# A change to a kernel

A Trainium2 kernel in Tile. Each change is traced through the code before it is run; then its result is given, and at the end why.

## The inputs

From the reference program:

~~~python
kernel_name = 'mk_cond_resid_d2_seqx_r2_c85c95'
~~~

The reference program's inputs, by name, type and shape:

~~~text
x: float32 [8, 512, 512]
cond_1024: float32 [8, 512]
L0_cond_base_layer: float32 [512, 512]
L0_cond_w1: float32 [512, 512]
L0_cond_b1: float32 [512]
L0_cond_w2: float32 [512, 8192]
L0_cond_b2: float32 [8192]
L0_cond_ln_g: float32 [512]
L0_cond_ln_b: float32 [512]
L1_cond_router_W: float32 [1024, 8]
L1_cond_router_bias: float32 [8]
L1_cond_w1: float32 [512, 1024]
L1_cond_w3: float32 [512, 1024]
L1_cond_w2: float32 [1024, 512]
L1_cond_W1e: float32 [8, 512, 512]
L1_cond_W2e: float32 [8, 512, 512]
~~~

## The kernel

This version passes the check below. Lines that stand in the diff are not repeated here, as marked.

~~~python
from contextlib import ExitStack
import concourse.bass as bass
import concourse.tile as tile
from concourse import mybir
from concourse.masks import make_identity
from concourse._compat import with_exitstack
F32 = mybir.dt.float32
F16 = mybir.dt.float16
I32 = mybir.dt.int32
U32 = mybir.dt.uint32
AF = mybir.ActivationFunctionType
ALU = mybir.AluOpType
AX = mybir.AxisListType
P = 128
D = 512
NB = 8
NT = 32
NE = 8
# ... lines 19 to 25 stand in the diff
SXA = 64.0
SH = 64.0
SW = 1024.0
SZ = 4.0
SG = 0.25
PASSES = ((0, 0), (0, 1), (1, 0))
@with_exitstack
def cond_resid_kernel(
    ctx: ExitStack,
    tc: tile.TileContext,
    x: bass.AP,
    cond: bass.AP,
    base_layer: bass.AP,
    c_w1: bass.AP,
    c_b1: bass.AP,
    c_w2: bass.AP,
    c_b2: bass.AP,
    ln_g: bass.AP,
    ln_b: bass.AP,
    router_W: bass.AP,
    router_bias: bass.AP,
    s_w1: bass.AP,
    s_w3: bass.AP,
    s_w2: bass.AP,
    W1e: bass.AP,
    W2e: bass.AP,
    out: bass.AP,
):
    nc = tc.nc
    PSUM = bass.MemoryType.PSUM
    xf = x.flatten_outer_dims()
    cst = ctx.enter_context(tc.tile_pool(name="cst", bufs=1, side="left"))
# ... lines 58 to 65 stand in the diff
    def split(hi, lo, src, scale):
        nc.scalar.activation(hi, src, AF.Copy, scale=scale)
        nc.vector.scalar_tensor_tensor(lo, src, scale, hi, op0=ALU.mult, op1=ALU.subtract)
    identF = cst.tile([P, P], F32, name="identF")
    make_identity(nc, identF)
    identH = cst.tile([P, P], F16, name="identH")
    nc.vector.tensor_copy(identH, identF)
    iotaF = cst.tile([P, P], F32, name="iotaF")
    iotaH = cst.tile([P, P], F16, name="iotaH")
    tokF = cst.tile([P, NT], F32, name="tokF")
    ones = cst.tile([P, P], F16, name="ones")
    nc.vector.memset(ones, 1.0)
    tri = cst.tile([P, P], F16, name="tri")
    nc.gpsimd.affine_select(
        out=tri, in_=ones, compare_op=ALU.is_gt, fill=0.0, base=0, pattern=[[1, P]], channel_multiplier=-1
    )
    bias8 = cst.tile([P, NE], F32, name="bias8")
    s_all = cst.tile([P, NT, NE], F32, name="s_all")
    idf = cst.tile([P, NT, 2], F32, name="idf")
    r16 = cst.tile([P, 4, 16], F16, name="r16")
    tb = cst.tile([P, NB, NE], F32, name="tb")
    sl = cst.tile([P, 2, NT], U32, name="sl")
# ... lines 88 to 105 stand in the diff
        nc.vector.tensor_copy(iotaF, iotaI)
        nc.vector.tensor_copy(iotaH, iotaI)
        tokI = p12.tile([P, NT], I32, tag="sz", bufs=2, name="tokI")
        nc.gpsimd.iota(tokI, pattern=[[P, NT]], base=-2048, channel_multiplier=1)
# ... lines 110 to 116 stand in the diff
        rwsb = p12.tile([P, 8, NE], F32, name="rwsb")
        b2sb = p12.tile([P, 2, 4, RANK], F32, name="b2sb")
        with nc.allow_non_contiguous_dma(reason="small vectors"):
# ... lines 120 to 126 stand in the diff
            for i in range(2):
                c = 2 * h + i
                nc.vector.scalar_tensor_tensor(
                    st[:, i, c * P : (c + 1) * P],
                    identF,
                    2.0,
                    st[:, i, c * P : (c + 1) * P],
                    op0=ALU.mult,
                    op1=ALU.add,
                )
# ... lines 137 to 163 stand in the diff
                    )
                    n += 1
        def base_block(b):
            for t in range(4):
                po = bank(("p1", "p3")[t % 2], 1, f"pb{b}_{t}")
                base_mm(po, b, t, True)
                nc.scalar.activation(y0_of(b, t), po, AF.Copy, scale=1.0 / (SX * SBASE))
        x_block(0)
        stats = p12.tile([NB, 6], F32, name="stats")
        nc.vector.bn_stats(stats, cond_sb)
        mv = p12.tile([NB, 2], F32, name="mv")
        nc.vector.bn_aggr(mv, stats)
        ve = p12.tile([NB, 1], F32, name="ve")
        nc.vector.tensor_scalar_add(ve, mv[:, 1:2], LN_EPS)
        rec = p12.tile([NB, 1], F32, name="rec")
        nc.vector.reciprocal(rec, ve)
        rs0 = p12.tile([NB, 1], F32, name="rs0")
        nc.scalar.activation(rs0, rec, AF.Sqrt)
        tn = p12.tile([NB, 1], F32, name="tn")
        nc.vector.tensor_mul(tn, rs0, rs0)
        nc.vector.tensor_mul(tn, tn, ve)
        nc.vector.tensor_scalar(tn, tn, -0.5, 1.5, op0=ALU.mult, op1=ALU.add)
        rs = p12.tile([NB, 1], F32, name="rs")
        nc.vector.tensor_mul(rs, rs0, tn)
        ae = p12.tile([NB, D], F32, tag="x2", bufs=2, name="ae")
        nc.vector.tensor_scalar(ae, cond_sb, mv[:, 0:1], rs, op0=ALU.subtract, op1=ALU.mult)
        nc.vector.tensor_mul(ae, ae, gb[:, 0, :])
        nc.vector.tensor_add(ae, ae, gb[:, 1, :])
        cT = p12.tile([P, 2, 4, NB], F32, name="cT")
        pct = bank("py", 4, "pct", (P, 2, 4, NB))
        for i, src in enumerate((ae, cond_sb)):
            for c in range(4):
                nc.tensor.transpose(pct[:, i, c, :], src[:, c * P : (c + 1) * P], identF[:NB, :NB])
# ... lines 197 to 203 stand in the diff
            for i in range(2):
                for c in range(4):
                    nc.tensor.matmul(
                        pht[:, 2 * h + i, :],
                        st[:, c, i * P : (i + 1) * P],
                        cT[:, 0, c, :],
                        start=(c == 0),
                        stop=(c == 3),
                    )
        hF = p12.tile([P, 4, NB], F32, name="hF")
        for j in range(4):
            nc.scalar.activation(hF[:, j, :], pht[:, j, :], AF.Gelu, bias=b1sb[:, j : j + 1])
        h16 = p12.tile([P, 4, 16], F16, name="h16")
        split(h16[:, :, 0:8], h16[:, :, 8:16], hF, SH)
        with nc.allow_non_contiguous_dma(reason="small vectors"):
            nc.sync.dma_start(rwsb, router_W.rearrange("(c p) e -> p c e", p=P))
            nc.sync.dma_start(b2sb, c_b2.rearrange("(a c p r) -> p a c r", a=2, p=P, r=RANK))
        nc.sync.dma_start(bias8, router_bias[None, :].to_broadcast([P, NE]))
        split(r16[:, :, 0:8], r16[:, :, 8:16], rwsb[:, 0:4, :], SW)
        ptl = bank("py", 4, "ptl", (NB, NE))
        for c in range(4):
            nc.tensor.matmul(
                ptl, cT[:, 1, c, :], rwsb[:, 4 + c, :], start=(c == 0), stop=(c == 3)
            )
        tl = p12.tile([NB, NE], F32, name="tl")
        nc.vector.tensor_copy(tl, ptl)
        tld = p12.tile([NB, NB, NE], F32, name="tld")
        nc.vector.tensor_tensor(
            tld,
            tl[:, None, :].to_broadcast([NB, NB, NE]),
            identF[:NB, :NB, None].to_broadcast([NB, NB, NE]),
            op=ALU.mult,
        )
        ones8 = p12.tile([NB, P], F32, name="ones8")
        nc.vector.memset(ones8, 1.0)
        ptb = bank("py", 4, "ptb", (P, NB, NE))
        nc.tensor.matmul(ptb, ones8, tld, start=True, stop=True)
        nc.vector.tensor_copy(tb, ptb)
# ... lines 242 to 257 stand in the diff
                    nc.tensor.matmul(
                        pxw[a][:, ch, r, :],
                        wh[:, hw, :].rearrange("p (d r) -> p r d", r=RANK)[:, r, :],
                        h16[:, kc, :],
                        start=(ch == 0 and kc == 0 and r == 0 and hw == 0),
                        stop=(ch == 3 and kc == 3 and r == RANK - 1 and hw == 1),
                        skip_group_check=True,
                    )
        def w2_end(a):
            xr = p12.tile([P, 4 * RANK, NB], F32, tag="x2", bufs=2, name=f"xr{a}")
            nc.vector.tensor_reduce(
                xr, pxw[a].rearrange("p c r (h b) -> p (c r) b h", h=2), AX.X, ALU.add
            )
            nc.vector.scalar_tensor_tensor(
                xab[a],
                xr,
                1.0 / (SH * SW),
                b2sb[:, a].rearrange("p c r -> p (c r)")[:, :, None].to_broadcast([P, 4 * RANK, NB]),
                op0=ALU.mult,
                op1=ALU.add,
            )
            v = xab[a].rearrange("p (c r) b -> p b c r", c=4)
            dst = (xap, xbp)[a]
            hi = dst[:, :, :, 0:8]
            nc.scalar.activation(hi, v, AF.Copy, scale=SXA)
            lo = dst[:, :, :, 8:16] if a == 0 else dst[:, :, :, 64:72]
            for c in range(4):
                nc.vector.scalar_tensor_tensor(
                    lo[:, :, c], v[:, :, c], SXA, hi[:, :, c], op0=ALU.mult, op1=ALU.subtract
                )
            if a == 0:
                for g in (32, 64):
                    nc.vector.tensor_copy(dst[:, :, :, g : g + 16], dst[:, :, :, 0:16])
            else:
                for g in (8, 32, 40):
                    nc.vector.tensor_copy(dst[:, :, :, g : g + 8], hi)
                nc.vector.tensor_copy(dst[:, :, :, 72:80], lo)
                for b in range(NB):
                    pt = bank("tr", 2, f"xbtp{b}", (96, 4, P), F16)
                    for c in range(4):
# ... lines 298 to 305 stand in the diff
                    if n == 15:
                        w2_end(0)
                    if n == 31:
                        w2_end(1)
            base_block(b)
        def lowrank_z(b):
            pz = bank("py", 4, f"pz{b}", (96, 512))
            n = 0
# ... lines 314 to 320 stand in the diff
            k = SZ / (SX * SXA)
            nc.scalar.activation(sz, pz, AF.Copy, scale=k)
            nc.vector.scalar_tensor_tensor(
                sz[32:64, :], pz[32:64, :], k, sz[32:64, :], op0=ALU.mult, op1=ALU.subtract
            )
            return sz
        def l0_block(b, fused):
            sz = lowrank_z(b)
            prt = bank("py", 4, f"prt{b}", (P, 4, 16))
            for t in range(4):
                po = bank(("p1", "p3")[t % 2], 1, f"pl{b}_{t}")
                if fused:
                    base_mm(po, b, t, False)
# ... lines 334 to 367 stand in the diff
                lg,
                1.0 / SW,
                tb[:, b : b + 1, :].to_broadcast([P, 4, NE]),
# ... lines 371 to 390 stand in the diff
                split(dst[:, 0, c, :], dst[:, 1, c, :], st, SW)
            else:
                f = 2 * (n - 8)
                sv = st.rearrange("p (f o) -> p f o", f=2)
                nc.sync.dma_start(
# ... lines 396 to 410 stand in the diff
        return p3.tile(list(shape), dtype, tag=tag, bufs=bufs, name=name)
    def dispatch():
        A = wtile("hT", 3, "dA", (P, 2, 256))
        B = wtile("hT", 3, "dB", (P, 2, 256))
# ... lines 415 to 420 stand in the diff
            nc.vector.tensor_tensor(
                te(C[:, k, :]),
                iotaF[:, None, 0:NE].to_broadcast([P, NT, NE]),
                idf[:, :, k : k + 1].to_broadcast([P, NT, NE]),
                op=ALU.is_equal,
            )
        nc.vector.tensor_add(C[:, 2, :], C[:, 0, :], C[:, 1, :])
        pd = bank("tr", 2, "pd", (P, 2, 256))
        nc.tensor.matmul(pd[:, 0, :], tri, C[:, 2, :], start=True, stop=True)
        nc.tensor.matmul(pd[:, 1, :], ones, C[:, 2, :], start=True, stop=True)
        nc.vector.tensor_copy(et(cn), te(pd[:, 1, :]).rearrange("p t e -> p e t"))
        nc.vector.tensor_tensor_scan(sc, cn, cn, 0.0, op0=ALU.add, op1=ALU.max)
        d8 = cst.tile([P, 6, NE], F32, name="d8")
        send, ne, nt, tinc, adj = (d8[:, i, :] for i in range(5))
        nc.vector.tensor_copy(send, et(sc)[:, :, NT - 1])
        nc.vector.tensor_copy(ne[:, 0:1], send[:, 0:1])
        nc.vector.tensor_tensor(ne[:, 1:], send[:, 1:], send[:, : NE - 1], op=ALU.subtract)
        n8 = cst.tile([P, NE], I32, name="n8")
        nc.vector.tensor_scalar_add(n8, ne, 127.0)
        nc.vector.tensor_single_scalar(n8, n8, 7, op=ALU.logical_shift_right)
        nc.vector.tensor_copy(nt, n8)
        nc.vector.tensor_tensor_scan(tinc, nt, nt, 0.0, op0=ALU.add, op1=ALU.max)
        nc.vector.tensor_tensor(adj, tinc, nt, op=ALU.subtract)
        nc.vector.scalar_tensor_tensor(adj, adj, 128.0, ne, op0=ALU.mult, op1=ALU.add)
        nc.vector.tensor_tensor(adj, adj, send, op=ALU.subtract)
        nc.vector.tensor_tensor(sc, sc, cn, op=ALU.subtract)
        nc.vector.tensor_tensor(
            et(sc), et(sc), adj[:, :, None].to_broadcast([P, NE, NT]), op=ALU.add
        )
# ... lines 450 to 456 stand in the diff
        for k in range(2):
            nc.vector.tensor_tensor(tmp, slm, C[:, k, :], op=ALU.mult)
            nc.vector.tensor_reduce(slf[:, k, :], te(tmp), AX.X, ALU.add)
        nc.vector.tensor_copy(sl, slf)
        nc.vector.tensor_single_scalar(qr[:, 0], sl, 7, op=ALU.logical_shift_right)
        nc.vector.tensor_single_scalar(qr[:, 1], sl, 127, op=ALU.bitwise_and)
        nc.vector.tensor_copy(qrf, qr)
        cmp = (
            B[0:1].rearrange("p a b -> p (a b)").bitcast(F16)[:, : NSLOT * NE]
        ).rearrange("p (j e) -> p j e", e=NE)
        nc.vector.tensor_tensor(
            cmp,
            iotaF[0:1, 0:NSLOT, None].to_broadcast([1, NSLOT, NE]),
            tinc[0:1, None, :].to_broadcast([1, NSLOT, NE]),
            op=ALU.is_ge,
        )
        ef = C[0:1, 3, :].bitcast(F32)[:, :NSLOT]
        nc.vector.tensor_reduce(ef, cmp, AX.X, ALU.add)
        nc.vector.tensor_scalar_min(eidx, ef, float(NE - 1))
# ... lines 476 to 484 stand in the diff
                    qrf[:, 0, k, t : t + 1],
                    tokF[:, t : t + 1],
                    op0=ALU.is_equal,
                    op1=ALU.mult,
                )
                nc.tensor.matmul(
                    pa, rt, qt, start=(t == 0 and k == 0), stop=(t == NT - 1 and k == 1)
                )
        nc.vector.tensor_scalar_add(ids, pa, 2048.0)
        for k in range(2):
            nc.vector.tensor_tensor(
                tmp, s_all.rearrange("p t e -> p (t e)"), C[:, k, :], op=ALU.mult
            )
            nc.vector.tensor_reduce(sk[:, k, :], te(tmp), AX.X, ALU.add)
        nc.vector.tensor_add(den[:, 0], sk[:, 0], sk[:, 1])
        nc.vector.tensor_scalar_add(den[:, 1], den[:, 0], 1e-9)
        nc.vector.reciprocal(den[:, 2], den[:, 1])
        nc.vector.tensor_single_scalar(den[:, 1], den[:, 0], 1e-9, op=ALU.is_gt)
        nc.vector.tensor_scalar(den[:, 3], den[:, 1], -0.5, 0.5, op0=ALU.mult, op1=ALU.add)
        nc.vector.tensor_mul(den[:, 2], den[:, 2], den[:, 1])
        for k in range(2):
# ... lines 506 to 620 stand in the diff
            for hx, hw in PASSES:
                nc.tensor.matmul(
                    po,
                    lhs[:, hx, c, :],
                    w[:, bass.ds(ev, 1), hw, c, :].rearrange("p a o -> p (a o)"),
                    start=(n == 0),
# ... lines 627 to 677 stand in the diff
    "L0_cond_base_layer",
    "L0_cond_w1",
    "L0_cond_b1",
    "L0_cond_w2",
    "L0_cond_b2",
    "L0_cond_ln_g",
    "L0_cond_ln_b",
    "L1_cond_router_W",
    "L1_cond_router_bias",
    "L1_cond_w1",
    "L1_cond_w3",
    "L1_cond_w2",
    "L1_cond_W1e",
    "L1_cond_W2e",
]
_OUTS = [((NT * P, D), "float32")]
def kernel(**inputs):
    import numpy as _np
    import concourse.bacc as _bacc
    import concourse.tile as _tile
    from concourse import mybir as _mybir
    from concourse.bass_utils import run_bass_kernel_spmd as _run
    nc = _bacc.Bacc("TRN2", target_bir_lowering=False, num_devices=1)
    arrays, args = {}, []
    for name in _INS:
        a = _np.ascontiguousarray(inputs[name])
        arrays[f"in_{name}_dram"] = a
        args.append(
            nc.dram_tensor(
                f"in_{name}_dram", a.shape, _mybir.dt.from_np(a.dtype), kind="ExternalInput"
            ).ap()
        )
    for i, (shape, dtype) in enumerate(_OUTS):
        dt = _mybir.dt.from_np(_np.dtype(dtype))
        args.append(nc.dram_tensor(f"out_{i}_dram", shape, dt, kind="ExternalOutput").ap())
    with _tile.TileContext(nc) as tc:
        cond_resid_kernel(tc, *args)
    r = _run(nc, [arrays], core_ids=[0])
    return r.results[0]["out_0_dram"].reshape(NB, NT * P // NB, D)
~~~

## The check

Each version is built for the chip and then run in the instruction-level simulator with its race detector on. The run must end, and the outputs must be finite and agree with the reference within bounds. A version can fail by a data race, a semaphore race, a deadlock, NaN or inf, wrong values, a read of memory that it has not written, or a refusal by the build. The simulator fills memory that was never written with NaN and refuses most reads of bytes that still belong to an earlier tile. Tile gives a tile its slot at its first write; tiles of one tag take their slots in the order in which the code first writes them, while other ready work may be reordered; a deadlock over slots is found when the kernel is built.

## Change 1, to the kernel above

~~~diff
--- before.py
+++ after.py
@@ -19,7 +19,8 @@
 HS = 1024
 RANK = 8
 NSLOT = 71
-NPRE = 6
+PRE = (0, 5, 3, 4, 1)
+POST = (2, 6, 7)
 LN_EPS = 1e-5
 SX = 16.0
 SBASE = 16.0
@@ -58,8 +59,8 @@
     big = ctx.enter_context(tc.tile_pool(name="big", bufs=1, side="left"))
     dram = ctx.enter_context(tc.tile_pool(name="dram", bufs=1, space=bass.MemoryType.DRAM))
     ps = ctx.enter_context(tc.tile_pool(name="ps", bufs=1, space=PSUM))
-    x2d = dram.tile([NT * P, D], F32, name="x2d")
-    bd = dram.tile([NPRE * 4 * P, D], F32, name="bd")
+    x2d = dram.tile([NT * P, 2 * D], F16, name="x2d")
+    bd = dram.tile([NB * 4 * P, D], F32, name="bd")
     yd = dram.tile([NSLOT * P, D], F32, name="yd")
     def bank(tag, bufs, name, shape=(P, 512), dtype=F32):
         return ps.tile(list(shape), dtype, tag=tag, bufs=bufs, name=name)
@@ -88,18 +89,79 @@
     gate = cst.tile([P, 2, NT], F32, name="gate")
     ids = cst.tile([P, NSLOT], U32, name="ids")
     eidx = cst.tile([1, NSLOT], I32, name="eidx")
-    xt = big.tile([P, NB, 2, 4, D], F16, name="xt")
+    xt = big.tile([P, NB, 4, 2, 4, P], F16, name="xt")
     ws1 = big.tile([P, 2, 4, HS], F16, name="ws1")
     ws3 = big.tile([P, 2, 4, HS], F16, name="ws3")
     ws2 = big.tile([P, 2, 8, D], F16, name="ws2")
+    wk = ctx.enter_context(tc.tile_pool(name="wk", bufs=1, side="left", reuse_waits="tile"))
+    w2e = xt.rearrange("p e t h c m -> p e (t h c m)").rearrange("p e (h c o) -> p e h c o", h=2, c=4)
+    w2st = ws1.rearrange("p a c n -> p (a c n)").bitcast(F32).rearrange("p (n w) -> p n w", n=4)
+    w2hl = ws3.rearrange("p a c n -> p (a c n)").rearrange("p (n h w) -> p n h w", n=4, h=2)
+    ws2v = ws2.rearrange("p a f o -> p (a f o)")
+    xbp = ws2v[:, 0 : NB * 4 * 96].rearrange("p (b c m) -> p b c m", b=NB, c=4)
+    y0a = ws2v[:, 4096:8192].bitcast(F32).rearrange("p (t o) -> p t o", t=4)
+    def transposed(dst, src):
+        nc.sync.dma_start_transpose(dst, src)
+    def stile(tag, bufs, name, shape=(P, D), dtype=F32):
+        return wk.tile(list(shape), dtype, tag=tag, bufs=bufs, name=name)
+    def shared_block(b, xsrc, finish, slot):
+        py = [bank("py", 4, f"py{b}_{t}") for t in range(4)]
+        def second(f, a):
+            for t in range(4):
+                for i, (ha, hw) in enumerate(PASSES):
+                    nc.tensor.matmul(
+                        py[t],
+                        a[:, ha, t * P : (t + 1) * P],
+                        ws2[:, hw, f, :],
+                        start=(f == 0 and i == 0),
+                        stop=(f == 7 and i == 2),
+                    )
+        prev = None
+        for f in range(8):
+            p1 = bank("p1", 1, f"p1_{b}_{f}")
+            p3_ = bank("p3", 1, f"p3_{b}_{f}")
+            for pp, w in ((p1, ws1), (p3_, ws3)):
+                n = 0
+                for c in range(4):
+                    for hw, hx in PASSES:
+                        nc.tensor.matmul(
+                            pp,
+                            w[:, hw, c, f * P : (f + 1) * P],
+                            xsrc[:, :, hx, c, :],
+                            start=(n == 0),
+                            stop=(n == 11),
+                        )
+                        n += 1
+            s = stile("s", 2, f"s{b}_{f}")
+            nc.scalar.activation(s, p1, AF.Silu, scale=1.0 / SW)
+            nc.vector.tensor_tensor(s, p3_, s, op=ALU.mult)
+            a = stile("aT", 2, f"a{b}_{f}", (P, 2, D), F16)
+            split(a[:, 0, :], a[:, 1, :], s, SG / SW)
+            if prev is not None:
+                second(*prev)
+            prev = (f, a)
+            slot()
+        second(*prev)
+        for t in range(4):
+            finish(b, t, py[t])
+    KS = 1.0 / (SG * SW * 3.0)
+    def finish_pre(b, t, py):
+        r0 = b * 512 + t * P
+        xh = stile("fxh", 2, f"fxh{b}_{t}", (P, 2, D), F16)
+        nc.sync.dma_start(xh.rearrange("p h c -> p (h c)"), x2d[r0 : r0 + P, :])
+        acc = stile("facc", 1, f"facc{b}_{t}")
+        nc.vector.scalar_tensor_tensor(acc, py, KS, xh[:, 0, :], op0=ALU.mult, op1=ALU.add)
+        nc.vector.tensor_tensor(acc, acc, xh[:, 1, :], op=ALU.add)
+        nc.sync.dma_start(bd[r0 : r0 + P, :], acc)
     with ExitStack() as c12:
         p12 = c12.enter_context(tc.tile_pool(name="p12", bufs=1, side="right", reuse_waits="tile"))
-        y0r = p12.tile([P, 3, 4, D], F32, name="y0r")
+        y0r = p12.tile([P, 2, 4, D], F32, name="y0r")
         def y0_of(b, t):
+            if b == 0:
+                return y0a[:, t, :]
             if b < 3:
-                return y0r[:, b, t, :]
-            slot = {3: 6, 4: 7}[b]
-            v = xt[:, slot].rearrange("p a b c -> p (a b c)").bitcast(F32)
+                return y0r[:, b - 1, t, :]
+            v = xt[:, b + 3].rearrange("p t h c m -> p (t h c m)").bitcast(F32)
             return v[:, t * D : (t + 1) * D]
         iotaI = p12.tile([P, P], I32, tag="sz", bufs=2, name="iotaI")
         nc.gpsimd.iota(iotaI, pattern=[[1, P]], base=0, channel_multiplier=0)
@@ -110,7 +172,7 @@
         nc.vector.tensor_copy(tokF, tokI)
         cond_sb = p12.tile([NB, D], F32, tag="x2", bufs=2, name="cond_sb")
         nc.sync.dma_start(cond_sb, cond)
-        gb = p12.tile([NB, 2, D], F32, tag="xs", bufs=2, name="gb")
+        gb = p12.tile([NB, 2, D], F32, tag="stg", bufs=3, name="gb")
         nc.sync.dma_start(gb[:, 0, :], ln_g[None, :].to_broadcast([NB, D]))
         nc.sync.dma_start(gb[:, 1, :], ln_b[None, :].to_broadcast([NB, D]))
         b1sb = p12.tile([P, 4], F32, name="b1sb")
@@ -120,7 +182,7 @@
             nc.sync.dma_start(b1sb, c_b1.rearrange("(c p) -> p c", p=P))
         bw = p12.tile([P, 2, 4, D], F16, name="bw")
         for h in range(2):
-            st = p12.tile([P, 2, D], F32, tag="stg", bufs=2, name=f"bst{h}")
+            st = p12.tile([P, 2, D], F32, tag="stg", bufs=3, name=f"bst{h}")
             nc.sync.dma_start(
                 st, base_layer[h * 256 : (h + 1) * 256, :].rearrange("(c p) o -> p c o", p=P)
             )
@@ -137,27 +199,22 @@
             split(bw[:, 0, 2 * h : 2 * h + 2, :], bw[:, 1, 2 * h : 2 * h + 2, :], st, SBASE)
         def x_block(b):
             for h in range(2):
-                xs = p12.tile([P, 2, D], F32, tag="xs", bufs=2, name=f"xs{b}_{h}")
+                xs = p12.tile([P, 2, D], F32, tag="stg", bufs=3, name=f"xs{b}_{h}")
                 r0 = b * 512 + h * 256
                 nc.sync.dma_start(xs, xf[r0 : r0 + 256, :].rearrange("(t p) c -> p t c", p=P))
-                for i in range(2):
-                    t = 2 * h + i
-                    pt = bank("tr", 2, f"xp{b}_{t}", (P, 4, P))
-                    for c in range(4):
-                        nc.tensor.transpose(pt[:, c, :], xs[:, i, c * P : (c + 1) * P], identF)
-                    split(
-                        xt[:, b, 0, :, t * P : (t + 1) * P],
-                        xt[:, b, 1, :, t * P : (t + 1) * P],
-                        pt,
-                        SX,
-                    )
+                xh = p12.tile([P, 2, 2, D], F16, tag="xh", bufs=2, name=f"xh{b}_{h}")
+                split(xh[:, :, 0, :], xh[:, :, 1, :], xs, SX)
+                transposed(
+                    xt[:, b, 2 * h : 2 * h + 2].rearrange("p t h c m -> p (t h c) m"),
+                    xh.rearrange("p t h c -> p (t h c)"),
+                )
         def base_mm(po, b, t, stop):
             n = 0
             for c in range(4):
                 for hx, hb in PASSES:
                     nc.tensor.matmul(
                         po,
-                        xt[:, b, hx, c, t * P : (t + 1) * P],
+                        xt[:, b, t, hx, c, :],
                         bw[:, hb, c, :],
                         start=(n == 0),
                         stop=(stop and n == 11),
@@ -197,7 +254,7 @@
         nc.vector.tensor_copy(cT, pct)
         pht = bank("py", 4, "pht", (P, 4, NB))
         for h in range(2):
-            st = p12.tile([P, 4, 256], F32, tag="stg", bufs=2, name=f"w1st{h}")
+            st = p12.tile([P, 4, 256], F32, tag="stg", bufs=3, name=f"w1st{h}")
             nc.sync.dma_start(
                 st, c_w1[:, h * 256 : (h + 1) * 256].rearrange("(c p) j -> p c j", p=P)
             )
@@ -242,16 +299,14 @@
         pxw = [bank("py", 4, f"pxw{a}", (P, 4, RANK, 16)) for a in range(2)]
         xab = [p12.tile([P, 4 * RANK, NB], F32, tag="sz", bufs=2, name=f"xab{a}") for a in range(2)]
         xap = p12.tile([P, NB, 4, 96], F16, name="xap")
-        xbp = p12.tile([P, NB, 4, 96], F16, name="xbp")
         nc.gpsimd.memset(xap.rearrange("p b c m -> p (b c m)").bitcast(F32), 0.0)
         nc.gpsimd.memset(xbp.rearrange("p b c m -> p (b c m)").bitcast(F32), 0.0)
         xbt = p12.tile([96, NB, D], F16, name="xbt")
         def w2_piece(n):
             a, ch, kc = n // 16, (n // 4) % 4, n % 4
-            st = p12.tile([P, 1024], F32, tag="stg", bufs=2, name=f"w2st{n}")
+            st, wh = w2st[:, n % 4, :], w2hl[:, n % 4]
             c0 = a * 4096 + ch * 1024
             nc.sync.dma_start(st, c_w2[kc * P : (kc + 1) * P, c0 : c0 + 1024])
-            wh = p12.tile([P, 2, 1024], F16, tag="w2h", bufs=2, name=f"w2h{n}")
             split(wh[:, 0, :], wh[:, 1, :], st, SW)
             for r in range(RANK):
                 for hw in range(2):
@@ -298,8 +353,7 @@
                         nc.tensor.transpose(pt[:, c, :], xbp[:, b, c, :], identH)
                     nc.vector.tensor_copy(xbt[:, b, :], pt.rearrange("p c o -> p (c o)"))
         for b in range(5):
-            if b:
-                x_block(b)
+            x_block(b + 1)
             for n in range(8 * b - 1 if b else 0, 8 * b + 7):
                 if n < 32:
                     w2_piece(n)
@@ -314,7 +368,7 @@
             for c in range(4):
                 for hx in range(2):
                     nc.tensor.matmul(
-                        pz, xap[:, b, c, :], xt[:, b, hx, c, :], start=(n == 0), stop=(n == 7)
+                        pz, xap[:, b, c, :], xt[:, b, :, hx, c, :], start=(n == 0), stop=(n == 7)
                     )
                     n += 1
             sz = p12.tile([96, 512], F16, tag="sz", bufs=2, name=f"sz{b}")
@@ -334,34 +388,29 @@
                 nc.tensor.matmul(
                     po, sz[:, t * P : (t + 1) * P], xbt[:, b, :], start=not fused, stop=True
                 )
-                x2 = p12.tile([P, D], F32, tag="x2", bufs=2, name=f"x2_{b}_{t}")
+                xh = p12.tile([P, 2, D], F16, tag="x2h", bufs=3, name=f"x2h{b}_{t}")
                 if fused:
-                    nc.scalar.activation(x2, po, AF.Copy, scale=1.0 / (SX * SBASE))
+                    split(xh[:, 0, :], xh[:, 1, :], po, 1.0 / (SX * SBASE))
                 else:
+                    x2 = p12.tile([P, D], F32, tag="x2", bufs=2, name=f"x2_{b}_{t}")
                     nc.vector.scalar_tensor_tensor(
                         x2, po, 1.0 / (SZ * SXA), y0_of(b, t), op0=ALU.mult, op1=ALU.add
                     )
+                    split(xh[:, 0, :], xh[:, 1, :], x2, 1.0)
                 r0 = b * 512 + t * P
-                nc.sync.dma_start(x2d[r0 : r0 + P, :], x2)
-                pt = bank("tr", 2, f"x2p{b}_{t}", (P, 4, P))
-                for c in range(4):
-                    nc.tensor.transpose(pt[:, c, :], x2[:, c * P : (c + 1) * P], identF)
-                split(
-                    xt[:, b, 0, :, t * P : (t + 1) * P],
-                    xt[:, b, 1, :, t * P : (t + 1) * P],
-                    pt,
-                    1.0,
-                )
+                xh = xh.rearrange("p h c -> p (h c)")
+                transposed(xt[:, b, t].rearrange("p h c m -> p (h c) m"), xh)
+                nc.sync.dma_start(x2d[r0 : r0 + P, :], xh)
                 for c in range(4):
                     for hx in range(2):
                         nc.tensor.matmul(
                             prt[:, t, :],
-                            xt[:, b, hx, c, t * P : (t + 1) * P],
+                            xt[:, b, t, hx, c, :],
                             r16[:, c, :],
                             start=(c == 0 and hx == 0),
                             stop=(c == 3 and hx == 1),
                         )
-            lg = p12.tile([P, 4, NE], F32, tag="lg", bufs=2, name=f"lg{b}")
+            lg = s_all[:, 4 * b : 4 * b + 4, :]
             nc.vector.tensor_reduce(lg, prt.rearrange("p t (h e) -> p t e h", h=2), AX.X, ALU.add)
             nc.vector.scalar_tensor_tensor(
                 lg,
@@ -371,20 +420,8 @@
                 op0=ALU.mult,
                 op1=ALU.add,
             )
-            sb = s_all[:, 4 * b : 4 * b + 4, :]
-            nc.scalar.activation(sb, lg, AF.Sigmoid)
-            sel = p12.tile([P, 4, NE], F32, tag="sel", bufs=2, name=f"sel{b}")
-            nc.vector.tensor_tensor(
-                sel, sb, bias8[:, None, :].to_broadcast([P, 4, NE]), op=ALU.add
-            )
-            for t in range(4):
-                mx = p12.tile([P, 8], F32, tag="mx", bufs=2, name=f"mx{b}_{t}")
-                nc.vector.max(mx, sel[:, t, :])
-                ix = p12.tile([P, 8], U32, tag="ix", bufs=2, name=f"ix{b}_{t}")
-                nc.vector.max_index(ix, mx, sel[:, t, :])
-                nc.vector.tensor_copy(idf[:, 4 * b + t, :], ix[:, 0:2])
         def load_shared(n):
-            st = p12.tile([P, 1024], F32, tag="stg", bufs=2, name=f"wst{n}")
+            st = p12.tile([P, 1024], F32, tag="stg", bufs=3, name=f"wst{n}")
             if n < 8:
                 w, dst, c = (s_w1, ws1, n) if n < 4 else (s_w3, ws3, n - 4)
                 nc.sync.dma_start(st, w[c * P : (c + 1) * P, :])
@@ -396,15 +433,20 @@
                     sv, s_w2[f * P : (f + 2) * P, :].rearrange("(f p) o -> p f o", p=P)
                 )
                 split(ws2[:, 0, f : f + 2, :], ws2[:, 1, f : f + 2, :], sv, SW)
-        for i, (b, fused) in enumerate(
-            ((0, 0), (5, 1), (3, 0), (4, 0), (6, 1), (1, 0), (7, 1), (2, 0))
-        ):
-            if fused:
+        for i, (b, fused) in enumerate(((0, 0), (5, 1), (3, 0), (4, 0), (6, 1), (7, 1))):
+            if b > 5:
                 x_block(b)
             l0_block(b, fused)
-            for n in range(2 * i, 2 * i + 2):
+            for n in range(3 * i, 3 * i + 3):
                 if n < 12:
                     load_shared(n)
+        later = [(1, 0), (2, 0)]
+        def slot0():
+            if slot0.n in (0, 3):
+                l0_block(*later.pop(0))
+            slot0.n += 1
+        slot0.n = 0
+        shared_block(PRE[0], xt[:, PRE[0]], finish_pre, slot0)
     p3 = ctx.enter_context(tc.tile_pool(name="p3", bufs=1, side="right", reuse_waits="tile"))
     w1t = p3.tile([P, NE, 2, 4, D], F16, name="w1t")
     def wtile(tag, bufs, name, shape=(P, D), dtype=F32):
@@ -415,6 +457,17 @@
         C = wtile("hT", 3, "dC", (P, 4, 256), F16)
         cn, sc = A[:, 0, :], A[:, 1, :]
         slm, tmp = B[:, 0, :], B[:, 1, :]
+        nc.scalar.activation(s_all, s_all, AF.Sigmoid)
+        sel = A[:, 0, :].rearrange("p (t e) -> p t e", e=NE)
+        nc.vector.tensor_tensor(
+            sel, s_all, bias8[:, None, :].to_broadcast([P, NT, NE]), op=ALU.add
+        )
+        mx = A[:, 1, :].rearrange("p (t e) -> p t e", e=NE)
+        ix = B[:, 0, :].rearrange("p (t e) -> p t e", e=NE).bitcast(U32)
+        for t in range(NT):
+            nc.vector.max(mx[:, t, :], sel[:, t, :])
+            nc.vector.max_index(ix[:, t, :], mx[:, t, :], sel[:, t, :])
+        nc.vector.tensor_copy(idf, ix[:, :, 0:2])
         te = lambda a: a.rearrange("p (t e) -> p t e", e=NE)
         et = lambda a: a.rearrange("p (e t) -> p e t", t=NT)
         for k in range(2):
@@ -450,7 +503,8 @@
         nc.vector.tensor_tensor(
             te(slm), te(pd[:, 0, :]), et(sc).rearrange("p e t -> p t e"), op=ALU.add
         )
-        E = wtile("hT", 3, "dE", (P, 8, 2, NT))
+        E = wtile("hh", 2, "dE", (P, 8, 2, NT))
+        RQ = wtile("hh", 2, "dRQ", (P, 4, 256), F16)
         slf, sk = E[:, 0], E[:, 1]
         qrf, den = E[:, 2:4], E[:, 4:6].rearrange("p a b t -> p (a b) t")
         qr = E[:, 6:8].bitcast(U32)
@@ -476,9 +530,9 @@
         pa = bank("tr", 2, "pa", (P, NSLOT))
         for t in range(NT):
             for k in range(2):
-                rt = cst.tile([P, P], F16, tag="rt", bufs=2, name=f"rt{t}_{k}")
+                rq = RQ[:, (2 * t + k) % 4]
+                rt, qt = rq[:, 0:P], rq[:, P : P + NSLOT]
                 nc.vector.tensor_scalar(rt, iotaH, qrf[:, 1, k, t : t + 1], None, op0=ALU.is_equal)
-                qt = cst.tile([P, NSLOT], F16, tag="qt", bufs=2, name=f"qt{t}_{k}")
                 nc.vector.tensor_scalar(
                     qt,
                     iotaH[:, 0:NSLOT],
@@ -506,115 +560,33 @@
             nc.vector.tensor_mul(gate[:, k, :], sk[:, k, :], den[:, 2])
             nc.vector.tensor_add(gate[:, k, :], gate[:, k, :], den[:, 3])
         nc.vector.tensor_scalar_mul(gate, gate, 1.0 / 3.0)
-    def shared_block(b, xsrc, finish, slot):
-        py = [bank("py", 4, f"py{b}_{t}") for t in range(4)]
-        def second(f, a):
-            for t in range(4):
-                for i, (ha, hw) in enumerate(PASSES):
-                    nc.tensor.matmul(
-                        py[t],
-                        a[:, ha, t * P : (t + 1) * P],
-                        ws2[:, hw, f, :],
-                        start=(f == 0 and i == 0),
-                        stop=(f == 7 and i == 2),
-                    )
-        prev = None
-        for f in range(8):
-            p1 = bank("p1", 1, f"p1_{b}_{f}")
-            p3_ = bank("p3", 1, f"p3_{b}_{f}")
-            for pp, w in ((p1, ws1), (p3_, ws3)):
-                n = 0
-                for c in range(4):
-                    for hw, hx in PASSES:
-                        nc.tensor.matmul(
-                            pp,
-                            w[:, hw, c, f * P : (f + 1) * P],
-                            xsrc[:, hx, c, :],
-                            start=(n == 0),
-                            stop=(n == 11),
-                        )
-                        n += 1
-            s = wtile("s", 2, f"s{b}_{f}")
-            nc.scalar.activation(s, p1, AF.Silu, scale=1.0 / SW)
-            nc.vector.tensor_tensor(s, p3_, s, op=ALU.mult)
-            a = wtile("aT", 2, f"a{b}_{f}", (P, 2, D), F16)
-            split(a[:, 0, :], a[:, 1, :], s, SG / SW)
-            if prev is not None:
-                second(*prev)
-            prev = (f, a)
-            slot()
-        second(*prev)
-        for t in range(4):
-            finish(b, t, py[t])
-    KS = 1.0 / (SG * SW * 3.0)
-    def finish_pre(b, t, py):
-        r0 = b * 512 + t * P
-        x2 = wtile("x2", 2, f"fx{b}_{t}")
-        nc.sync.dma_start(x2, x2d[r0 : r0 + P, :])
-        nc.vector.scalar_tensor_tensor(x2, py, KS, x2, op0=ALU.mult, op1=ALU.add)
-        nc.sync.dma_start(bd[r0 : r0 + P, :], x2)
-    def gather_y(n):
-        ys = []
-        for k in range(2):
-            y = wtile("stg", 3, f"yg{n}_{k}")
-            nc.gpsimd.indirect_dma_start(
-                out=y,
-                out_offset=None,
-                in_=yd,
-                in_offset=bass.IndirectOffsetOnAxis(ap=sl[:, k, n : n + 1], axis=0),
-            )
-            ys.append(y)
-        return ys
-    def combine(n, acc, ys):
-        for k in range(2):
-            nc.vector.scalar_tensor_tensor(
-                acc, ys[k], gate[:, k, n : n + 1], acc, op0=ALU.mult, op1=ALU.add
-            )
-        nc.sync.dma_start(out[n * P : (n + 1) * P, :], acc)
-    def combine_pre(n):
-        acc = wtile("hT", 3, f"acc{n}")
-        nc.sync.dma_start(acc, bd[n * P : (n + 1) * P, :])
-        combine(n, acc, gather_y(n))
-    def finish_post(b, t, py):
-        n = b * 4 + t
-        x2 = wtile("x2", 2, f"fx{b}_{t}")
-        nc.sync.dma_start(x2, x2d[n * P : (n + 1) * P, :])
-        nc.vector.scalar_tensor_tensor(x2, py, KS, x2, op0=ALU.mult, op1=ALU.add)
-        combine(n, x2, gather_y(n))
     def load_expert(src, dst, e, c):
-        st = wtile("stg", 3, f"est{e}_{c}")
+        st = wtile("hT", 3, f"est{e}_{c}")
         nc.sync.dma_start(st, src[e, c * P : (c + 1) * P, :])
         split(dst[:, e, 0, c, :], dst[:, e, 1, c, :], st, SW)
     dispatch()
     loads = [(W1e, w1t, e, c) for e in range(NE) for c in range(4)]
-    loads += [(W2e, xt, e, c) for e in (6, 7) for c in range(4)]
-    for b in range(NPRE):
-        state = {"n": 0}
+    loads += [(W2e, w2e, e, c) for e in POST + PRE[:1] for c in range(4)]
+    for b in PRE[1:]:
         def slot():
-            state["n"] += 1
-            for _ in range(2 if b else 1):
+            for _ in range(2):
                 if loads:
                     load_expert(*loads.pop(0))
         shared_block(b, xt[:, b], finish_pre, slot)
-        loads += [(W2e, xt, b, c) for c in range(4)]
+        loads += [(W2e, w2e, b, c) for c in range(4)]
     while loads:
         load_expert(*loads.pop(0))
     def ex_gather(j):
-        xg = wtile("stg", 3, f"xg{j}")
+        xg = stile("fxh", 2, f"xg{j}", (P, 2 * D), F16)
         nc.gpsimd.indirect_dma_start(
             out=xg,
             out_offset=None,
             in_=x2d,
             in_offset=bass.IndirectOffsetOnAxis(ap=ids[:, j : j + 1], axis=0),
         )
-        return xg
-    def transpose_split(src, tag, bufs, name):
-        pt = bank("tr", 2, name + "p", (P, 4, P))
-        for c in range(4):
-            nc.tensor.transpose(pt[:, c, :], src[:, c * P : (c + 1) * P], identF)
-        dst = wtile(tag, bufs, name, (P, 2, 4, P), F16)
-        split(dst[:, 0], dst[:, 1], pt, 1.0)
-        return dst
+        xT = stile("aT", 2, f"xgt{j}", (P, 2, 4, P), F16)
+        transposed(xT.rearrange("p h c m -> p (h c) m"), xg)
+        return xT
     def ex_mm(po, lhs, w, ev):
         n = 0
         for c in range(4):
@@ -627,51 +599,90 @@
                     stop=(n == 11),
                 )
                 n += 1
-    xgs, xts, gs, evs = {}, {}, {}, {}
-    for j in range(3):
-        xgs[j] = ex_gather(j)
-    xts[0] = transpose_split(xgs.pop(0), "aT", 2, "xgt0")
-    for j in range(NSLOT + 1):
-        if j + 3 < NSLOT:
-            xgs[j + 3] = ex_gather(j + 3)
-        hT = None
-        if j:
-            hT = transpose_split(gs.pop(j - 1), "hT", 3, f"ht{j - 1}")
+    LAG = 2
+    xts, hts, evs = {0: ex_gather(0)}, {}, {}
+    for j in range(NSLOT + LAG):
         if j + 1 < NSLOT:
-            xts[j + 1] = transpose_split(xgs.pop(j + 1), "aT", 2, f"xgt{j + 1}")
+            xts[j + 1] = ex_gather(j + 1)
         if j < NSLOT:
             evs[j] = nc.tensor.value_load(eidx[0:1, j : j + 1], min_val=0, max_val=NE - 1)
             ph = bank(("p1", "p3")[j % 2], 1, f"ph{j}")
             ex_mm(ph, xts.pop(j), w1t, evs[j])
-            g = wtile("s", 2, f"g{j}")
+            g = stile("s", 2, f"g{j}")
             nc.scalar.activation(g, ph, AF.Gelu, scale=1.0 / SW)
-            gs[j] = g
-        if j:
-            po = bank("py", 4, f"pe{j - 1}")
-            ex_mm(po, hT, xt, evs.pop(j - 1))
-            y = wtile("x2", 2, f"y{j - 1}")
+            hh = wtile("hh", 2, f"hh{j}", (P, 2, D), F16)
+            split(hh[:, 0, :], hh[:, 1, :], g, 1.0)
+            hts[j] = wtile("hT", 3, f"ht{j}", (P, 2, 4, P), F16)
+            transposed(
+                hts[j].rearrange("p h c m -> p (h c) m"), hh.rearrange("p h c -> p (h c)")
+            )
+        if j >= LAG:
+            i = j - LAG
+            po = bank("py", 4, f"pe{i}")
+            ex_mm(po, hts.pop(i), w2e, evs.pop(i))
+            y = stile("s", 2, f"y{i}")
             nc.scalar.activation(y, po, AF.Copy, scale=1.0 / SW)
-            nc.sync.dma_start(yd[(j - 1) * P : j * P, :], y)
-    pre = list(range(NPRE * 4))
-    for b in range(NPRE, NB):
-        xsrc = w1t[:, b - NPRE]
+            nc.sync.dma_start(yd[i * P : (i + 1) * P, :], y)
+    xp = w1t.rearrange("p e h c o -> p e (h c o)")
+    np_ = len(POST)
+    rows = xp[:, np_:].rearrange("p e n -> p (e n)").bitcast(F32).rearrange(
+        "p (n o) -> p n o", o=D
+    )
+    nrow = [0]
+    def row():
+        nrow[0] += 1
+        return rows[:, (nrow[0] - 1) % (4 * (NE - np_)), :]
+    def summed(n):
+        acc, ys = row(), []
+        for k in range(2):
+            y = row()
+            nc.gpsimd.indirect_dma_start(
+                out=y,
+                out_offset=None,
+                in_=yd,
+                in_offset=bass.IndirectOffsetOnAxis(ap=sl[:, k, n : n + 1], axis=0),
+            )
+            ys.append(y)
+        if n // 4 in POST:
+            xh = row().bitcast(F16)
+            nc.sync.dma_start(xh, x2d[n * P : (n + 1) * P, :])
+            nc.gpsimd.tensor_tensor(acc, xh[:, 0:D], xh[:, D : 2 * D], op=ALU.add)
+        else:
+            nc.sync.dma_start(acc, bd[n * P : (n + 1) * P, :])
+        for k in range(2):
+            nc.vector.scalar_tensor_tensor(
+                acc, ys[k], gate[:, k, n : n + 1], acc, op0=ALU.mult, op1=ALU.add
+            )
+        return acc
+    def result(n, acc):
+        nc.sync.dma_start(out[n * P : (n + 1) * P, :], acc)
+    def finish_post(b, t, py):
+        acc = accs.pop(t)
+        nc.vector.scalar_tensor_tensor(acc, py, KS, acc, op0=ALU.mult, op1=ALU.add)
+        result(b * 4 + t, acc)
+    for i, b in enumerate(POST):
         for t in range(4):
             r0 = b * 512 + t * P
-            xr = wtile("stg", 3, f"xr{b}_{t}")
-            nc.sync.dma_start(xr, x2d[r0 : r0 + P, :])
-            pt = bank("tr", 2, f"xrp{b}_{t}", (P, 4, P))
-            for c in range(4):
-                nc.tensor.transpose(pt[:, c, :], xr[:, c * P : (c + 1) * P], identF)
-            split(
-                xsrc[:, 0, :, t * P : (t + 1) * P], xsrc[:, 1, :, t * P : (t + 1) * P], pt, 1.0
-            )
+            transposed(
+                xp[:, i, t * 1024 : (t + 1) * 1024].rearrange("p (i m) -> p i m", m=P),
+                x2d[r0 : r0 + P, :],
+            )
+    pre = [4 * b + t for b in PRE for t in range(4)]
+    for i, b in enumerate(POST):
+        xsrc = xp[:, i].rearrange("p (t h c m) -> p t h c m", t=4, h=2, c=4)
+        state, accs = [0], {}
         def slot():
-            for _ in range(2):
-                if pre:
-                    combine_pre(pre.pop(0))
+            state[0] += 1
+            if state[0] >= 5:
+                t = state[0] - 5
+                accs[t] = summed(4 * b + t)
+            elif i or state[0] > 1:
+                for _ in range(2):
+                    if pre:
+                        n = pre.pop(0)
+                        result(n, summed(n))
         shared_block(b, xsrc, finish_post, slot)
-    while pre:
-        combine_pre(pre.pop(0))
+    assert not pre
 _INS = [
     "x",
     "cond_1024",
~~~

### Trace

1. The hunks, in order.
   - Constants: `NPRE` gives way to `PRE` and `POST`.
   - DRAM: `x2d` becomes F16 of 1024 columns, and `bd` grows to all blocks.
   - `xt` becomes [P, 8, 4, 2, 4, 128]. A new pool `wk` holds tags s, aT, fxh and facc.
   - Views are laid over `xt`, `ws1`, `ws3` and `ws2`. `shared_block` moves up, and `finish_pre` sums hi and lo.
   - `y0r` loses a block, and `y0_of` is remapped.
   - Tag `stg` goes to 3 buffers and absorbs `xs`. `x_block` transposes by DMA.
   - `xbp` moves into `ws2`, and the `c_w2` staging into `ws1`/`ws3`.
   - `l0_block` writes hi/lo rows and transposes by DMA. The sigmoid and top-2 move to `dispatch`.
   - The block order changes, with blocks 1 and 2 run inside `shared_block(0)` through `slot0`.
   - `dispatch` reuses A, B, `dE` and `dRQ`. The expert loop gets `LAG = 2`, and the tail uses rows in `w1t`.

2. Space.
   - `cst` from the visible tiles: 512+256+512+256+128+256+256+32+1024+256+128+256+256+256+288+288+192+32 = 5184 bytes.
   - `big`: 65536+3×16384 = 114688.
   - `wk`: 4096+4096+4096+2048 = 14336.
   - `p3`: 65536 + 3×2048 (hT) + 2×2048 (hh) = 75776.
   - The sum is 209984, against about 208 KiB, so it fits by about 2,800 bytes on the lines printed.
   - `p12` large tiles: y0r 16384, stg 12288, sz 2048, x2 4096, bw 8192, xh 8192, xap 6144, xbt 8192, x2h 6144, which is 71680. About 2 KiB of small tiles is added, less than `p3` takes.

3. Do the overlaid views collide while live?
   - `xbp` takes 8×4×96 = 3072 F16 elements of `ws2`, and `y0a` takes 4096 to 8191, that is 2048 fp32 or four tiles of 512. They are disjoint.
   - `xbp` is last read by the transposes into `xbt`, and `y0a` by `l0_block(0)` at i=0.
   - `load_shared` reaches `ws2` at n=8, in trip i=2, later in the code.
   - `w2st` is 4×1024 fp32, exactly `ws1`. `w2hl` is 4×2×1024 F16, exactly `ws3`.
   - These are views of one tile, so Tile's access history orders the reuse.

4. Are xt[6] and xt[7] overwritten before their parked values are read?
   - `xt[:, b + 3]` parks base block 3 in slot 6 and block 4 in slot 7.
   - The order is 0, 5, 3, 4, 6, 7, and `x_block(b)` runs only for `b > 5`, after `l0_block(3)` and `l0_block(4)`. `x_block(5)` ran at loop trip b=4.
   - The values are consumed first.

5. Are the new DMA transposes legal? The source is F16, the destination is SBUF, the partition count is 128, and they issue from `nc.sync`. The Trainium skill on DMA requires HWDGE, a 2-byte dtype and an SBUF destination, all met. Every printed transpose goes through one stream, so the corruption it describes between two streams does not arise.

6. PSUM tags come next. The bank requests are `py` 4, `p1` 1, `p3` 1 and `tr` 2, eight banks in all. Every slot is spoken for, so `shared_block` with a nested `l0_block` needs its slots counted.
   - `shared_block` makes four `py` tiles, but they take slots only at their first write, in `second`.
   - `second(f, a)` first runs at f=1, because `prev` is None at f=0. It writes all four `py[t]`.
   - They are last read by `finish(b, t, py[t])`, after f=7.

7. Run `slot0` by hand. `slot0.n` starts at 0.
   - f=0: n=0 is in (0, 3), so `l0_block(1, 0)` runs and n becomes 1. `py0_*` is not yet written. `pz1` and `prt1` each take a `py` slot and free it after their reads. This trip is sound.
   - f=1: `second` with f=0 writes py0_0 to py0_3, so four of four `py` slots are held. n becomes 2.
   - f=2: `second` with f=1 accumulates. n becomes 3.
   - f=3: p1_0_3, p3_0_3, s, a and `second` with f=2 come first, then `slot0` with n=3 calls `l0_block(2, 0)`.

8. What does `l0_block(2, 0)` ask for? `sz = lowrank_z(b)` does `pz = bank("py", 4, f"pz{b}", (96, 512))`, and then comes `prt = bank("py", 4, f"prt{b}", (P, 4, 16))`. Both are a fifth or later tile of tag `py`. All four slots hold open accumulators of block 0, with `stop=(f == 7 and i == 2)` still ahead. So `pz2` waits until a `finish_pre(0, t, ...)` has read its tile.

9. Can the scheduler run the rest of block 0 first, which would free `py`?
   - It may reorder ready work, but tiles of one tag are first written in code order.
   - `l0_block(2, 0)` also uses `po = bank(("p1", "p3")[t % 2], 1, f"pl{b}_{t}")`. On tag `p1`, pl2_0 and pl2_2 stand between p1_0_3 and p1_0_4.
   - With `fused` false, pl2_0's only matmul is `sz[:, t * P : (t + 1) * P]` against `xbt`, with `start=not fused`. It needs `sz`, which is read from `pz2`.
   - So p1_0_4 cannot be written before pl2_0.
   - The chain: pz2 waits for a release of py0_t; that needs `second(7)`; that needs a0_7; that needs p1_0_7, after p1_0_4; that follows pl2_0; that needs sz2; that needs pz2. The circle is closed on every schedule.

10. Could the omitted lines of `l0_block` or `lowrank_z` break it? The matmul `pz, xap[:, b, c, :], xt[:, b, :, hx, c, :]` and the activation reading `pz` into `sz` are visible, so `pz2` is really written and really feeds `sz`. No hidden line can give `py` a fifth slot, since `bufs` is 4 at each printed call.

11. Remaining places, briefly.
   - In `dispatch`, `ix` and `sel` are dead before the scan data of A and B is written.
   - The tail `rows` view has 5×4096/1024 = 20 rows, equal to `4 * (NE - np_)`.
   - The expert loop holds at most three `hts` on tag `hT` with bufs 3.
   - The `pre` list has 20 entries. The drain slots before state 5 number 3 for i=0 and 4 for each of i=1 and 2, 11 in all, at 2 each: 22, enough for `assert not pre`.
   - None of these fails earlier.

12. Weighing: the `py` cycle at f=3 of block 0 does not depend on timing, and slot allocation comes before any simulation. The operands and the space sum give no earlier refusal. The forecast is a deadlock over PSUM slots, found at build.

Verdict before the run: it deadlocks (chance of passing: 4 in 100).

### Result

The version deadlocked.

~~~text
DeadlockException: Deadlock detected!
Tile fxh0_2_2473 (needed by I-2474, InstDMACopy from kernel.py::151) is waiting for a slot of tag 'fxh' of pool 'wk' (bufs=2); all of that tag's slots are held by fxh0_0_2461, fxh0_1_2467.
Tile pz2_2190 (needed by I-2191, InstMatmult from kernel.py::370) is waiting for a slot of tag 'py' of pool 'ps' (bufs=4); all of that tag's slots are held by py0_0_1939, py0_1_1940, py0_2_1941, py0_3_1942.
If the tiles on a line above must be live at the same time, raise bufs= for their tag or give some of them another tag.
  line 724, in kernel: with _tile.TileContext(nc) as tc:
~~~

## Trying a fix

Steps 7 to 9 found it: pz2_2190 needs a fifth `py` slot while py0_0_1939 to py0_3_1942 hold all four. The fxh0_2_2473 line follows from it. Block 2 must run before `second` first writes, so both blocks belong in the first slot.

~~~diff
--- before.py
+++ after.py
@@ -443,6 +443,7 @@
         later = [(1, 0), (2, 0)]
         def slot0():
-            if slot0.n in (0, 3):
-                l0_block(*later.pop(0))
+            if slot0.n == 0:
+                while later:
+                    l0_block(*later.pop(0))
             slot0.n += 1
         slot0.n = 0
~~~

At f=0 `prev` is None, so pz1, prt1, pz2 and prt2 are written before any py0 tile and are released by their own readers. The `p1` and `p3` tiles of both blocks then precede p1_0_1. No tile or byte is added. The remaining risk is a fault further on that the build never reached: the shared `ws2` views, the transposes, the reused dispatch tiles or the rows in the tail. The counts read from the printed lines show none. Chance of passing: 80 in 100.

The patched version was refused by the build.

~~~text
NotImplementedError: out of registers and spilling not implemented
Failure during register allocation:
No available registers for PE_tmp_7217
Allocatable registers: 54
  Neighbor PE_tmp_7215 is using register Some(61)
  Neighbor PE_tmp_load_eidx_91_4628 is using register Some(9)
  Neighbor PE_tmp_load_eidx_91_5173 is using register Some(20)
  Neighbor PE_tmp_load_eidx_91_5734 is using register Some(31)
  Neighbor PE_tmp_load_eidx_91_6295 is using register Some(42)
  Neighbor PE_tmp_load_eidx_91_6856 is using register Some(53)
  Neighbor PE_tmp_load_eidx_91_7162 is using register Some(59)
  Neighbor PE_tmp_load_eidx_91_4765 is using register Some(12)
  Neighbor PE_tmp_load_eidx_91_5326 is using register Some(23)
  ... and 44 more neighbors
Computing register values again before their reads did not free enough registers.
[cut]
~~~

### A second try, on top of the first

The slot deadlock is gone; the build now reaches register allocation. PE_tmp_7217 finds none of 54 registers free; the neighbors printed include loads of `eidx` from 4628 to 7162, and 44 more are not named. `value_load` in the expert loop reads only `eidx`, finished in `dispatch`, and takes no tile slot. The change put DMA transposes between gather and `ex_mm`, so TensorE likely waits there and ready loads of later j move ahead. Each value lives until `ex_mm` on `w2e`, `LAG` trips later. 71 loads can then outnumber 54 registers. `hts` alone could hold about three. A repair must tie each load to progress of the loop. Passing `eidx` column j + 2 through an operation that also reads g of trip j does so for all later trips and leaves the value unchanged.

~~~diff
--- before.py
+++ after.py
@@ -612,4 +612,13 @@
             g = stile("s", 2, f"g{j}")
             nc.scalar.activation(g, ph, AF.Gelu, scale=1.0 / SW)
+            if j + 2 < NSLOT:
+                nc.vector.scalar_tensor_tensor(
+                    eidx[0:1, j + 2 : j + 3],
+                    g[0:1, 0:1],
+                    0.0,
+                    eidx[0:1, j + 2 : j + 3],
+                    op0=ALU.mult,
+                    op1=ALU.add,
+                )
             hh = wtile("hh", 2, f"hh{j}", (P, 2, D), F16)
             split(hh[:, 0, :], hh[:, 1, :], g, 1.0)
~~~

The load of trip j + 2 now waits for g of trip j, and three `hT` slots bound the lag of the second product, so about five indices live at once. A finite g times zero adds nothing, and indices 0 to 7 survive fp32 exactly. New risks are the mixed F32 and I32 operands and address temporaries that may still crowd the registers. The simulator has not yet run this version, so the transposes and tail views could also fail. Chance of passing: 66 in 100.

The patched version passed the check.

The run confirms that both refusals are gone; the patched version was not run on a chip. The patch cures both faults. It moves block 2 from the slot of f=3 to that of f=0 and adds 69 vector operations. In the first try, "must" is too strong: `pz` and `prt` on tag `tr` are another place to mend. In the second, "must tie each load" is too strong, since columns 0 and 1 stay ungated. TensorE's waiting was not shown.

## Why change 1 failed

The deciding rule is the check's own: tiles of one tag are first written in code order, so ready work cannot step over a nested block on tag `p1`. In the kernel before the change, `l0_block` with the same two `py` requests ran before any `shared_block`, which protected it.

The second fault follows another rule. A register is held from `value_load` to its last reader, and a load whose input is ready may be moved ahead of the loop, since no tile slot limits it. A dependence on the loop's progress, or another ordering edge to it, bounds how many are live. Before the change the TensorE transposes in each trip likely kept the loads near their products. That the loads ran ahead is inferred from the refusal and from the pass once they were tied to g.

On a chip. The build stops while the instructions are being ordered, so no program exists and nothing reaches a chip.

The trace in hindsight. The forecast was right. Step 9 decided it, on the trip that step 7 gave. The trace did not foresee the `fxh` line, which is a consequence, nor the register refusal that the deadlock hid: step 11 counted the tiles of the expert loop but not its index values. The deadlock message bears out step 10, as it names pz2 and the four `py` tiles that hold the slots, and moving block 2 ended the deadlock. The patched version's pass agrees with the space sum of step 2 and the remaining places of step 11.

To carry over. When work is nested inside a loop that holds all slots of a PSUM tag open across trips, check every tile the nested code takes from that tag. Then check whether the outer loop's next tile on another shared tag must follow the nested work. For values held in registers, ask also what keeps their loads from running ahead.
